# A change to a kernel

A Trainium2 kernel in raw Bass. Each change is traced through the code before it is run; then its result is given, and at the end why.

## The inputs

From the reference program:

~~~python
kernel_name = 'mk_xattn_ffn_d4_seqx_r8_b258b1'
~~~

The reference program's inputs, by name, type and shape:

~~~text
x: float32 [8, 128, 256]
ctx_2048: float32 [8, 128, 256]
L0_ffn_gate_w: float32 [8, 256]
L0_ffn_w13: float32 [8, 512, 256]
L0_ffn_w2: float32 [8, 256, 256]
L0_ffn_sw1: float32 [256, 256]
L0_ffn_sw2: float32 [256, 256]
L0_ffn_sw3: float32 [256, 256]
L0_ffn_expert_bias: float32 [8]
L1_ffn_w1: float32 [1024, 256]
L1_ffn_g1: float32 [256]
L1_ffn_w2: float32 [1024, 256]
L1_ffn_g2: float32 [256]
L1_ffn_w3: float32 [256, 1024]
L1_ffn_g3: float32 [1024]
L2_xattn_ln_w: float32 [256]
L2_xattn_ln_b: float32 [256]
L2_xattn_wq: float32 [2048, 256]
L2_xattn_wq_scale: float32 []
L2_xattn_q_in_scale: float32 [256]
L2_xattn_wqx: float32 [2048, 256]
L2_xattn_wqx_scale: float32 []
L2_xattn_qx_in_scale: float32 [256]
L2_xattn_wk: float32 [1024, 256]
L2_xattn_wk_scale: float32 []
L2_xattn_k_in_scale: float32 [256]
L2_xattn_wv: float32 [1024, 256]
L2_xattn_wv_scale: float32 []
L2_xattn_v_in_scale: float32 [256]
L2_xattn_w_kv_x: float32 [2048, 256]
L2_xattn_qln_w: float32 [128]
L2_xattn_qln_b: float32 [128]
L2_xattn_kln_w: float32 [128]
L2_xattn_kln_b: float32 [128]
L2_xattn_qxln_w: float32 [128]
L2_xattn_qxln_b: float32 [128]
L2_xattn_kxln_w: float32 [128]
L2_xattn_kxln_b: float32 [128]
L2_xattn_wproj: float32 [256, 4096]
L2_xattn_proj_w_scale: float32 []
L2_xattn_proj_in_scale: float32 []
L2_xattn_proj_smooth: float32 [4096]
L2_ffn_positions: int32 [2, 128]
L2_ffn_ln1_w: float32 [256]
L2_ffn_ln2_w: float32 [256]
L2_ffn_q_w: float32 [3072, 256]
L2_ffn_kv_w: float32 [4160, 256]
L2_ffn_o_w: float32 [256, 2048]
L2_ffn_gate_w: float32 [16, 256]
L2_ffn_w1: float32 [16, 352, 256]
L2_ffn_w2: float32 [16, 256, 176]
L2_ffn_sh_gu_w: float32 [704, 256]
L2_ffn_sh_down_w: float32 [256, 352]
L3_xattn_Wq: float32 [256, 2048]
L3_xattn_Wk: float32 [256, 2048]
L3_xattn_Wv: float32 [256, 2048]
L3_xattn_Wo: float32 [2048, 256]
L3_ffn_w_gate: float32 [704, 256]
L3_ffn_w_up: float32 [704, 256]
L3_ffn_w_down: float32 [256, 704]
L3_ffn_up_reorder_index: int32 [256]
L3_ffn_down_reorder_index: int32 [704]
~~~

## The kernel

This version passes the check below. Parts that the changes do not touch are left out, as marked.

~~~python
from contextlib import ExitStack
import numpy as np
import concourse.bass as bass
from concourse import mybir
ALU = mybir.AluOpType
ACT = mybir.ActivationFunctionType
AX = mybir.AxisListType
F32 = mybir.dt.float32
BF16 = mybir.dt.bfloat16
F32R = mybir.dt.float32r
I32 = mybir.dt.int32
U16 = mybir.dt.uint16
P = 128
B = 8
# ... lines 15 to 18 left out
HD = 128
QUADS = NH // 4
def wait(eng, sem, value):
    if isinstance(value, (int, np.integer)) and value <= 0:
        return
    eng.wait_ge(sem, value)
# ... lines 25 to 43 left out
def head_by_head(eng, heads, head):
    def body(b, u, next_one=True):
        for h in range(heads):
# ... lines 47 to 58 left out
def is_zero(b):
    return isinstance(b, int) and b == 0
def quad_before(b, u, i, quads):
    return (b, u, i - 1) if i else (b - 1, 1 - u, quads - 1)
def quad_behind(b, u, i, quads):
    return (b, u, i + 1) if i < quads - 1 else (b + 1, 1 - u, 0)
# ... lines 65 to 137 left out
def normalise_all(nc, G, T, out, eps=1e-5):
# ... lines 139 to 150 left out
        last = dve.tensor_scalar(out[:, b, :], G.x[:, b, :], T.mv[:, b, 0:1], T.rstd[:, b:b + 1],
                                 ALU.subtract, ALU.mult)
# ... lines 153 to 176 left out
        which = list(range(B)[part])
# ... lines 178 to 233 left out
def stage_l0_xattn(nc, G, A, C):
    with ExitStack() as ctx:
# ... lines 236 to 249 left out
        out_ready, added, added_up = T.sem("out_ready"), T.sem("added"), T.sem("added_up")
        scale = D ** -0.5
        SHIFT = 0.125
        with nc.Block() as block:
# ... lines 254 to 328 left out
            def _(pe):
                def scores(b):
                    pe.wait_ge(T.ln_ready, b + 1)
                    wait(pe, probs_ready, b - 1)
                    for c in range(KC):
                        last = nc.tensor.matmul(psS[b % 2][:, c, :], G.ctx[:, b, c * P:(c + 1) * P], q[:, b, :],
                                                start=True, stop=True)
                    last.then_inc(scores_ready, 1)
# ... lines 337 to 345 left out
                scores(0)
                scores(1)
                for b in range(B):
                    if b + 2 < B:
                        scores(b + 2)
# ... lines 351 to 356 left out
def route(nc, order, scores, ranked, rank, gt, eq, before, n_experts):
# ... lines 358 to 363 left out
    order.step(dve.tensor_tensor(eq[:, :, :, :], eq[:, :, :, :],
                                 before[:, :, :].unsqueeze(1).to_broadcast(full), ALU.mult))
    order.step(dve.tensor_tensor(gt[:, :, :, :], gt[:, :, :, :], eq[:, :, :, :], ALU.add))
    order.step(dve.tensor_reduce(rank[:, :, :], gt[:, :, :, :], AX.X, ALU.add))
def stage_l0_ffn(nc, G, A, C):
    with ExitStack() as ctx:
# ... lines 370 to 386 left out
        scores = T.sb("scores", [P, B, E0])
# ... lines 388 to 390 left out
        before = T.sb("before", [P, E0, E0])
# ... lines 392 to 423 left out
        hm_turned, hm_ready, out_ready, added, before_made = (
            T.sem("hm_turned"), T.sem("hm_ready"), T.sem("out_ready"), T.sem("added"), T.sem("before_made"))
# ... lines 426 to 436 left out
        with nc.Block() as block:
# ... lines 438 to 475 left out
            def _(pool):
                nc.gpsimd.memset(before[:, :, :], 1.0).then_inc(before_made, 1)
                pool.wait_ge(before_made, 1)
                nc.gpsimd.affine_select(out=before[:, :, :], in_=before[:, :, :], compare_op=ALU.is_gt, fill=0.0,
# ... lines 480 to 511 left out
            def _(dve):
# ... lines 513 to 538 left out
                o.step(nc.vector.tensor_scalar(scores[:, :, :], scores[:, :, :], 1.0, 0.5, ALU.add, ALU.mult))
                o.step(nc.vector.tensor_tensor(ranked[:, :, :], scores[:, :, :],
                                               ebias[:, :].unsqueeze(1).to_broadcast([P, B, E0]), ALU.add))
                route(nc, o, scores, ranked, rank, gt, eq, before, E0)
# ... lines 543 to 546 left out
                for k in range(TOP0):
                    o.mark(nc.vector.tensor_tensor(own[:, k, :, :], mask[:, k, :, :], scores[:, :, :], ALU.mult))
# ... lines 549 to 604 left out
            def _(act):
# ... lines 606 to 616 left out
                nc.scalar.activation(scores[:, :, :], psO[:, 0:B * E0].rearrange("p (b e) -> p b e", b=B),
# ... lines 618 to 804 left out
def stage_l1_xattn(nc, G, A, V, W):
    with ExitStack() as ctx:
        T = Pool(nc, ctx, "l1a")
        HEADS = 8
        HD = P // HEADS
# ... lines 810 to 828 left out
        turned, pT_ready, pv_done, added = T.sem("turned"), T.sem("pT_ready"), T.sem("pv_done"), T.sem("added")
# ... lines 830 to 835 left out
        with nc.Block() as block:
# ... lines 837 to 907 left out
            def _(act):
                def spread_values():
                    act.wait_ge(zeroed, 1)
                    for s in range(2):
                        heads = lambda t: t.rearrange("p c b (g s k) -> p (c b) g s k", s=2, k=HD)[:, :, :, s, :]
                        nc.scalar.copy(heads(vs[:, s, :, :, :]), heads(G.ctxT[:, :, :, :])).then_inc(vs_made, 1)
# ... lines 914 to 928 left out
            def _(pe):
                def scores(n):
                    b, s, groups = place(n)
                    u = n % 2
                    pe.wait_ge(q_ready, b + 1)
                    pe.wait_ge(ks_ready, b + 1)
                    wait(pe, probs_ready, 2 * (n - 1))
                    for m in range(2):
                        for j, g in enumerate(groups):
                            ins = nc.tensor.matmul(psS[2 * u + j][:, m, :], q[32 * g:32 * g + 32, b, m * P:(m + 1) * P],
                                                   ks[32 * g:32 * g + 32, b, s, :], start=True, stop=True)
                            if m == 1:
                                ins.then_inc(scores_ready, 1)
# ... lines 942 to 963 left out
                scores(0)
                for n in range(N + 3):
                    if n + 1 < N:
                        scores(n + 1)
# ... lines 968 to 975 left out
def stage_l1_ffn(nc, G, A, W, V, I):
    with ExitStack() as ctx:
# ... lines 978 to 1026 left out
        vh_ready, rh_ready, q3_ready, turned3, q3T_ready, out_ready, added = (
            T.sem("vh_ready"), T.sem("rh_ready"), T.sem("q3_ready"), T.sem("turned3"), T.sem("q3T_ready"),
            T.sem("out_ready"), T.sem("added"))
# ... lines 1030 to 1035 left out
        with nc.Block() as block:
# ... lines 1037 to 1077 left out
            def _(dve):
# ... lines 1079 to 1152 left out
                def step(b, u, next_one):
                    gate(b, u)
                    if is_zero(b):
# ... lines 1156 to 1182 left out
            def _(act):
# ... lines 1184 to 1199 left out
                def step(b, u, next_one):
# ... lines 1201 to 1208 left out
                    if not is_zero(b):
# ... lines 1210 to 1228 left out
            def _(pe):
# ... lines 1230 to 1237 left out
                def up_projections(b, u):
                    pe.wait_ge(qT_ready, b + 1)
                    wait(pe, h_ready, b)
                    for j in range(2):
                        if is_zero(b):
# ... lines 1243 to 1257 left out
                def third(b):
                    pe.wait_ge(q3T_ready, b + 1)
                    wait(pe, added, b)
                    if is_zero(b):
# ... lines 1262 to 1280 left out
class Attention:
# ... lines 1282 to 1323 left out
    def scores(self, nc, pe, n, qT, kT, i, mask=None, ident=None):
        wait(pe, self.probs_ready, n)
        if mask is not None:
            nc.tensor.matmul(self.psS[:, :, :], ident, mask, start=True, stop=False)
        for j in range(4):
            h = 4 * i + j
            last = nc.tensor.matmul(self.psS[:, j, :], qT[:, h, :], kT[:, h // self.rep, :],
                                    start=mask is None, stop=mask is None or j == 3)
        last.then_inc(self.scores_ready, 1)
# ... lines 1333 to 1350 left out
GU_PIECES = [(0, 256), (256, 512), (512, I3)]
# ... lines 1352 to 1361 left out
class GatedWeightsPrep:
# ... lines 1363 to 1406 left out
        last = (IC3 - 1) * P
# ... lines 1408 to 1463 left out
    def on_vector(self, dve, G, h, added):
# ... lines 1465 to 1622 left out
class GatedTokens:
    FIRST = 2 * QUADS + 2
    TAKES = len(GU_PIECES)
# ... lines 1626 to 1650 left out
    def at_slot(self, h, lag):
        s, k = divmod(h - self.FIRST - lag, 2 * QUADS)
        return s if k == 0 and 0 <= s < B else None
    def store(self, sp, G, s):
        sp.wait_ge(self.x_final, s + 1)
        sp.dma_start(G.out[s, :, :], G.x[:, s, :]).then_inc(self.stored, 16)
    def on_sync(self, sp, G, A):
        sp.wait_ge(self.stored, 16 * B)
    def on_gpsimd(self, pool, G, s):
        pool.wait_ge(self.var_ready, s + 1)
        wait(pool, self.gu_taken, self.TAKES * s)
        self.nc.gpsimd.tensor_tensor(self.frstd[:, :], self.fve[:, :], G.minus_half[:, 0:1], ALU.pow)\
            .then_inc(self.rstd_ready, 1)
    def x_stats(self, dve, G, s, added):
        nc, o = self.nc, self.o
        dve.wait_ge(added, s + 1)
        o.step(nc.vector.bn_stats(self.fstats[:, :], G.x[:, s, :]))
        o.step(nc.vector.bn_aggr(self.fmv[:, :], self.fstats[:, :]))
        wait(dve, self.rstd_ready, s)
        nc.vector.tensor_scalar(self.fve[:, :], self.fmv[:, 1:2], 1e-5, None, ALU.add).then_inc(self.var_ready, 1)
        o.step(nc.vector.scalar_tensor_tensor(out=self.xm[:, :], in0=G.x[:, s, :], scalar=self.fmv[:, 0:1],
                                              in1=self.W.up_mask[:, :], op0=ALU.subtract, op1=ALU.mult))
        o.step(nc.vector.tensor_reduce(self.amax[:, :], self.xm[:, :], AX.X, ALU.max, apply_absolute_value=True))
        o.step(nc.vector.reciprocal(self.inv[:, :], self.amax[:, :]))
    def x_quantise(self, dve, s):
        nc, o = self.nc, self.o
        o.step(nc.vector.tensor_scalar(self.xm[:, :], self.xm[:, :], self.inv[:, :], FP8_MAX, ALU.mult, ALU.mult))
        wait(dve, self.xq_turned, s)
        fp8_round(nc, o, self.xm[:, :], self.xmagic[:, :], self.xtotal[:, :], self.xq[:, :]).then_inc(self.xq_ready, 1)
    def take(self, dve, s, k):
        nc, o, W = self.nc, self.o, self.W
        ps = self.gu_banks[s][k]
        a, z = GU_PIECES[k]
        if k == 0:
            dve.wait_ge(self.rstd_ready, s + 1)
            o.step(nc.vector.tensor_scalar(self.sx[:, :], self.amax[:, :], self.frstd[:, :], 1.0 / FP8_MAX, ALU.mult, ALU.mult))
            wait(dve, self.silu_ready, s)
        dve.wait_ge(self.gu_ready, self.TAKES * s + k + 1)
        nc.vector.scalar_tensor_tensor(out=self.gate[:, a:z], in0=ps[:, 0:z - a], scalar=self.sx[:, :],
                                       in1=W.gate_row[:, a:z], op0=ALU.mult, op1=ALU.mult)
        nc.vector.tensor_tensor(self.up[:, a:z], ps[:, 256:256 + z - a], W.up_row[:, a:z], ALU.mult)\
            .then_inc(self.gu_taken, 1)
    def hidden(self, dve, s):
        nc, o = self.nc, self.o
        dve.wait_ge(self.gu_taken, self.TAKES * (s + 1))
        dve.wait_ge(self.silu_ready, s + 1)
        o.step(nc.vector.tensor_tensor(self.up[:, :], self.up[:, :], self.silu[:, :], ALU.mult))
        o.step(nc.vector.tensor_reduce(self.tmax[:, :], self.up[:, :], AX.X, ALU.max, apply_absolute_value=True))
        o.mark(nc.vector.reciprocal(self.tinv[:, :], self.tmax[:, :]))
        o.step(nc.vector.tensor_scalar(self.st[:, s % 2:s % 2 + 1], self.tmax[:, :], self.sx[:, :], 1.0 / FP8_MAX, ALU.mult, ALU.mult))
    def quantise(self, dve, s):
        self.level(dve, s)
        self.snap(dve, s)
    def level(self, dve, s):
        nc, o = self.nc, self.o
        o.step(nc.vector.tensor_scalar(self.up[:, :], self.up[:, :], self.tinv[:, :], FP8_MAX, ALU.mult, ALU.mult))
        fp8_level(nc, o, self.up[:, :], self.tmagic[:, :])
    def snap(self, dve, s):
        nc, o = self.nc, self.o
        wait(dve, self.t_turned, s)
        fp8_snap(nc, o, self.up[:, :], self.tmagic[:, :], self.ttotal[:, :], self.tq[:, :]).then_inc(self.tq_ready, 1)
    def finish(self, dve, G, s):
        nc = self.nc
        dve.wait_ge(self.out_ready, s + 1)
        nc.vector.scalar_tensor_tensor(out=self.y[:, :], in0=self.psy[:, 0:D], scalar=self.st[:, s % 2:s % 2 + 1], in1=self.W.down_row[:, :],
                                       op0=ALU.mult, op1=ALU.mult).then_inc(self.y_taken, 1)
        dve.wait_ge(self.y_taken, s + 1)
        nc.vector.tensor_tensor(G.x[:, s, :], G.x[:, s, :], self.y[:, :], ALU.add).then_inc(self.x_final, 1)
    def on_vector(self, dve, G, h, added):
        s = self.at_slot(h, 0)
        if s is not None:
            self.x_stats(dve, G, s, added)
# ... lines 1723 to 1732 stand in the diff
        if s is not None:
            self.level(dve, s)
# ... lines 1735 to 1745 stand in the diff
        for k in range(self.TAKES):
            self.take(dve, B - 2, k)
        self.x_stats(dve, G, B - 1, added)
        self.x_quantise(dve, B - 1)
        self.hidden(dve, B - 2)
        self.quantise(dve, B - 2)
        self.finish(dve, G, B - 3)
        for k in range(self.TAKES):
            self.take(dve, B - 1, k)
        self.finish(dve, G, B - 2)
        self.hidden(dve, B - 1)
        self.quantise(dve, B - 1)
        self.finish(dve, G, B - 1)
    def copy_x(self, act, s):
        act.wait_ge(self.xq_turned, s + 1)
        wait(act, self.gu_ready, self.TAKES * s)
        self.nc.scalar.copy(self.xqT[:, :, :], self.x_banks[s][:, 0:D].rearrange("p (c t) -> p c t", c=KC)).then_inc(self.xqT_ready, 1)
    def silus(self, act, s):
        act.wait_ge(self.gu_taken, self.TAKES * (s + 1))
        self.nc.scalar.activation(self.silu[:, :], self.gate[:, :], ACT.Silu).then_inc(self.silu_ready, 1)
    def copy_t(self, act, s):
        last = IC3 - 1
        act.wait_ge(self.t_turned, s + 1)
        wait(act, self.out_ready, s)
# ... lines 1770 to 1782 stand in the diff
        self.copy_t(act, B - 3)
        self.silus(act, B - 2)
        self.copy_x(act, B - 1)
        self.copy_t(act, B - 2)
        self.silus(act, B - 1)
        self.copy_t(act, B - 1)
    def turn_x(self, pe, G, s):
        pe.wait_ge(self.xq_ready, s + 1)
        wait(pe, self.xqT_ready, s)
        if s < B - 1:
            wait(pe, self.y_taken, s - 1)
            wait(pe, self.gu_taken, self.TAKES * s)
        for c in range(KC):
            last = self.nc.tensor.transpose(self.x_banks[s][:, c * P:(c + 1) * P], self.xq[:, c * P:(c + 1) * P], G.identb[:, :])
        last.then_inc(self.xq_turned, 1)
    def gate_and_up(self, pe, s, k):
        a, z = GU_PIECES[k]
        ps = self.gu_banks[s][k]
        if k == 0:
            pe.wait_ge(self.xqT_ready, s + 1)
            wait(pe, self.gu_taken, self.TAKES * s)
            wait(pe, self.tqT_ready, s - 1)
        for w, at in ((self.W.gateT, 0), (self.W.upT, 256)):
            for c in range(KC):
                last = self.nc.tensor.matmul(ps[:, at:at + z - a], self.xqT[:, c, :], w[:, c, a:z],
                                             start=(c == 0), stop=(c == KC - 1))
        last.then_inc(self.gu_ready, 1)
    def turn_t(self, pe, G, s):
        pe.wait_ge(self.tq_ready, s + 1)
        wait(pe, self.tqT_ready, s)
        if s < B - 2:
            pe.wait_ge(self.gu_taken, self.TAKES * (s + 2))
        for t in range(IC3):
            r = rows3(t)
            last = self.nc.tensor.transpose(self.psb[0:r, t * P:(t + 1) * P], self.tq[:, t * P:t * P + r], G.identb[:, :])
        last.then_inc(self.t_turned, 1)
    def down(self, pe, s):
        pe.wait_ge(self.tqT_ready, s + 1)
        wait(pe, self.y_taken, s)
        for t in range(IC3):
            r = rows3(t)
            last = self.nc.tensor.matmul(self.psy[:, 0:D], self.tqT[0:r, t, :], self.W.downT[0:r, t, :],
# ... lines 1825 to 1840 stand in the diff
    def wait_turned(self, pe, b, i):
        pass
    def end_tensor(self, pe, G):
        self.turn_t(pe, G, B - 3)
        self.down(pe, B - 3)
        self.turn_x(pe, G, B - 1)
        for k in range(self.TAKES):
            self.gate_and_up(pe, B - 1, k)
        self.turn_t(pe, G, B - 2)
        self.down(pe, B - 2)
        self.turn_t(pe, G, B - 1)
        self.down(pe, B - 1)
def fp8_level(nc, order, v, magic):
    order.step(nc.vector.tensor_scalar(magic.bitcast(I32), v.bitcast(I32), EXPONENT, None, ALU.bitwise_and))
    order.step(nc.vector.tensor_scalar(magic, magic, FP8_LEAST, GRID, ALU.max, ALU.mult))
def fp8_snap(nc, order, v, magic, total, dst):
    order.step(nc.vector.tensor_tensor(total, v, magic, ALU.add))
    return nc.vector.tensor_tensor(dst, total, magic, ALU.subtract)
def fp8_round(nc, order, v, magic, total, dst):
    fp8_level(nc, order, v, magic)
    return fp8_snap(nc, order, v, magic, total, dst)
def attention_16(nc, G, A, prefix, weights, scale, causal, residual, side, home, rms_w=None, eps=1e-6, R=None):
    with ExitStack() as ctx:
        T = Pool(nc, ctx, prefix, None if causal else G)
        columns = KC * NH * HD
        wq, wk, wv = (home[:, j * columns:(j + 1) * columns].rearrange("p (c o) -> p c o", c=KC) for j in range(3))
        if causal:
            wo = T.sb("wo", [P, NH, D])
        else:
            wq, wo = R.wq, home[:, 0:NH * D].rearrange("p (h d) -> p h d", h=NH)
        tokens = residual
        L = G.norm
        var_ready, rstd_ready = L.var_ready[prefix], L.rstd_ready[prefix]
        if causal:
            lnw, rrms = G.row, L.rrms
            mask = T.sb("mask", [P, 4, P], BF16)
        xr = T.sb("xr", [P, D])
        xT = [T.sb(f"xT{u}", [P, KC, P]) for u in range(2)]
        qT = [T.sb(f"qT{u}", [P, NH, P]) for u in range(2)]
        kT = [T.sb(f"kT{u}", [P, NH, P]) for u in range(2)]
        v = [T.sb(f"v{u}", [P, NH, HD]) for u in range(2)]
        oT = T.sb("oT", [P, 2, 4, P])
        at = Attention(T, scale)
        psQ = [T.ps(f"psQ{u}", [P, 4, P]) for u in range(3)]
        psY = T.ps("psY", [P, D])
        psX = at.psO[:, 0:KC, :]
        side.place(T, at, psQ)
        wo_loaded = T.sem("wo_loaded")
        loaded = [T.sem(f"loaded{i}") for i in range(QUADS)]
        kv_loaded = [T.sem(f"kv_loaded{u}") for u in range(2)]
        order, x_ready, x_turned, xT_ready = (
            T.sem("order"), T.sem("x_ready"), T.sem("x_turned"), T.sem("xT_ready"))
        q_done, k_done, v_done, q_ready, k_ready, v_ready = (
            T.sem("q_done"), T.sem("k_done"), T.sem("v_done"), T.sem("q_ready"), T.sem("k_ready"), T.sem("v_ready"))
        oT_ready, oT_used, added, mask_made = (
            T.sem("oT_ready"), T.sem("oT_used"), T.sem("added"), T.sem("mask_made"))
        side.added = added
        if causal:
            side.v_done = v_done
        LAST = slice(B - 1, B)
        with nc.Block() as block:
            @block.sync
            def _(sp):
                def columns(i):
                    cols = slice(4 * i * HD, 4 * (i + 1) * HD)
                    for t, src in zip((wq, wk, wv), weights):
                        if len(src.shape) == 4:
                            for c in range(KC):
                                sp.dma_start(t[:, c, cols].rearrange("p (h r) -> p h r", h=4),
                                             src[:, c, 4 * i:4 * (i + 1), :]).then_inc(loaded[i], 16)
# ... lines 1911 to 1917 left out
                if causal:
# ... lines 1919 to 1923 left out
                sp.dma_start(wo[:, :, :], weights[-1]).then_inc(wo_loaded, 16)
                if not causal:
                    for b in range(2, B + 4):
                        if b < B:
                            keys_and_values(b)
                        if b >= 4:
                            side.store(sp, G, b - 4)
                side.on_sync(sp, G, A)
            @block.gpsimd
            def _(pool):
                if causal:
# ... lines 1935 to 1939 left out
                    L.invert(pool, LAST, var_ready, 5, rstd_ready, rms=True)
                    side.on_gpsimd(pool, G, A)
                else:
                    def invert(b):
                        L.invert(pool, slice(b, b + 1), var_ready, b + 1, rstd_ready)
                    R.gather(G, 2)
                    invert(1)
                    R.gather(G, 3)
                    for b in range(B):
                        if b + 2 < B:
                            invert(b + 2)
                        if b > 0:
                            side.on_gpsimd(pool, G, b - 1)
                        if b + 4 < B:
                            pool.wait_ge(R.mixed_first, b + 3)
                            R.gather(G, b + 4)
                    side.on_gpsimd(pool, G, B - 1)
            @block.vector
            def _(dve):
                T.order = o = Order(dve, order)
                def normalise(b):
                    dve.wait_ge(rstd_ready, 1 if b < LAST.start else 2)
                    o.step(nc.vector.tensor_scalar(tokens[:, b, :], G.x[:, b, :], L.mv[:, b, 0:1], L.rstd[:, b:b + 1],
                                                   ALU.subtract, ALU.mult))
                if causal:
                    normalise(0)
                    dve.wait_ge(G.row_loaded, 16)
                def stats(b):
                    if causal or b == 0:
                        return
                    R.mix_on_vector(dve, G, b)
                    dve.wait_ge(R.mixed_first, b + 1)
                    L.variance(dve, o, G.x, slice(b, b + 1), var_ready)
                def scale_tokens(b):
                    wait(dve, x_turned, b)
                    if not causal:
                        dve.wait_ge(rstd_ready, b + 1)
                    if causal:
                        nc.vector.scalar_tensor_tensor(out=xr[:, :], in0=tokens[:, b, :],
                                                       scalar=rrms[:, bass.ds(b, 1)], in1=lnw[:, :],
                                                       op0=ALU.mult, op1=ALU.mult).then_inc(x_ready, 1)
                    else:
                        nc.vector.tensor_scalar(xr[:, :], tokens[:, b, :], column(L.mv, b, 0), column(L.rstd, b),
                                                ALU.subtract, ALU.mult).then_inc(x_ready, 1)
                def copy_tokens(b, u):
                    dve.wait_ge(x_turned, b + 1)
                    wait(dve, v_done if causal else q_done, QUADS * (b - 1))
                    nc.vector.tensor_copy(xT[u][:, :, :], psX[:, :, :]).then_inc(xT_ready, 1)
                def prepare(b, u):
                    stats(b)
                    scale_tokens(b)
                    if causal and b == 0:
                        normalise(1)
                        L.variance(dve, o, G.x, LAST, var_ready, rms_eps=eps)
                    copy_tokens(b, u)
                    if causal and b == 0:
                        for rest in range(2, B):
                            normalise(rest)
                def project(b, u, i):
                    if not causal:
                        return
                    dve.wait_ge(v_done, QUADS * b + i + 1)
                    nc.vector.tensor_copy(v[u][:, 4 * i:4 * i + 4, :], psQ[2][:, :, :]).then_inc(v_ready, 1)
                def copy_values(b, u, i):
                    n = QUADS * b + i
                    dve.wait_ge(at.o_ready, n + 1)
                    wait(dve, oT_used, n - 1)
                    nc.vector.tensor_copy(oT[:, i % 2, :, :], at.psO[:, :, :]).then_inc(oT_ready, 1)
                def add(b):
                    dve.wait_ge(oT_used, QUADS * (b + 1))
# ... lines 2010 to 2018 stand in the diff
                        stats(b + 2)
# ... lines 2020 to 2026 stand in the diff
                        project(*piece)
                    side.on_vector(dve, G, 2 * (QUADS * b + i) + 1, added)
                def finish():
                    copy_values(B - 1, 1, QUADS - 1)
                    add(B - 1)
                    side.end_vector(dve, G, added)
                pipeline(QUADS, prepare, project, quad, lambda: None, finish)
            @block.scalar
            def _(act):
                def project(b, u, i):
                    n = QUADS * b + i
                    act.wait_ge(q_done, n + 1)
                    wait(act, at.scores_ready, QUADS * (b - 1))
                    nc.scalar.copy(qT[u][:, 4 * i:4 * i + 4, :], psQ[0][:, :, :]).then_inc(q_ready, 1)
                    if not causal:
                        return
                    act.wait_ge(k_done, n + 1)
                    nc.scalar.copy(kT[u][:, 4 * i:4 * i + 4, :], psQ[1][:, :, :]).then_inc(k_ready, 1)
                def quad(b, u, i, pieces, more, inputs):
                    at.exponentials(nc, act, QUADS * b + i, i % 2)
                    for piece in pieces:
                        project(*piece)
                    side.on_scalar(act, 2 * (QUADS * b + i))
                    at.copy_turned(nc, act, QUADS * b + i)
                    side.on_scalar(act, 2 * (QUADS * b + i) + 1)
                pipeline(QUADS, lambda b, u: None, project, quad, lambda: None, lambda: side.end_scalar(act))
            @block.tensor
            def _(pe):
                if causal:
                    pe.wait_ge(mask_made, 2)
                def prepare(b, u):
                    pe.wait_ge(x_ready, b + 1)
                    wait(pe, xT_ready, b)
                    for c in range(KC):
                        last = nc.tensor.transpose(psX[:, c, :], xr[:, c * P:(c + 1) * P], G.ident[:, :])
                    last.then_inc(x_turned, 1)
                def project(b, u, i):
                    n = QUADS * b + i
                    if is_zero(b):
                        pe.wait_ge(*((loaded[i], 64) if causal else (R.wq_loaded, 16)))
                    if i == 0:
                        pe.wait_ge(xT_ready, b + 1)
                    banks = ((0, wq, q_done, q_ready), (1, wk, k_done, k_ready)) if causal else ((0, wq, q_done, q_ready),)
                    for bank, w, done, free in banks:
                        wait(pe, free, n)
                        for j in range(4):
                            h = 4 * i + j
                            for c in range(KC):
                                last = nc.tensor.matmul(psQ[bank][:, j, :], w[:, c, h * HD:(h + 1) * HD],
                                                        xT[u][:, c, :], start=(c == 0), stop=(c == KC - 1))
                        last.then_inc(done, 1)
                    if not causal:
                        return
                    wait(pe, v_ready, n)
                    for c in range(KC):
                        last = nc.tensor.matmul(psQ[2][:, :, :], xT[u][:, c, :], wv[:, c, 4 * i * HD:4 * (i + 1) * HD],
                                                start=(c == 0), stop=(c == KC - 1))
                    last.then_inc(v_done, 1)
                def scores(b, u, i):
                    pe.wait_ge(q_ready, QUADS * b + i + 1)
                    if causal:
                        pe.wait_ge(k_ready, QUADS * b + i + 1)
                    elif i == 0:
                        pe.wait_ge(kv_loaded[u], 32 * (b // 2 + 1))
                    at.scores(nc, pe, QUADS * b + i, qT[u], kT[u], i, mask[:, :, :] if causal else None,
                              G.identb[:, :])
                def values(b, u, i):
                    if causal:
                        pe.wait_ge(v_ready, QUADS * b + i + 1)
                    if i == 2 and b < B - 2:
# ... lines 2097 to 2113 stand in the diff
                        values(*before)
# ... lines 2115 to 2131 stand in the diff
S1, S2 = NH * HD, NG * HD
class CondWeights:
    CASTS = [("wk", "L2x_wkT", 0, 2), ("wv", "L2x_wvT", 0, 2), ("wq", "L2x_wqT", 0, 1), ("wq", "L2x_wqT", 1, 2),
             ("wqx", "L2x_wqxT", 0, 1), ("wqx", "L2x_wqxT", 1, 2)] + \
            [("wproj", "L2x_wprojT", 8 * k, 8 * k + 8) for k in range(4)]
    def __init__(self, nc, G, ctx):
        T = Pool(nc, ctx, "cw", G)
        self.wq, self.wqx = T.sb("wq", [P, KC, S1], F32R), T.sb("wqx", [P, KC, S1], F32R)
        self.wk, self.wv = T.sb("wk", [P, KC, S2], F32R), T.sb("wv", [P, KC, S2], F32R)
        self.wproj = T.sb("wproj", [P, 2 * NH, D], BF16)
        self.wkv = T.sb("wkv", [P, KC, 2 * S2])
        self.lnw, self.lnb = T.sb("lnw", [P, D]), T.sb("lnb", [P, D])
        self.in_row = T.sb("in_row", [P, 4, D])
        self.scales = T.sb("scales", [P, 40])
        self.inverse = T.sb("inverse", [P, 40])
        self.wscale = T.sb("wscale", [P, 8])
        self.wsq = T.sb("wsq", [P, 4])
        self.head_w, self.head_b = T.sb("head_w", [P, 4]), T.sb("head_b", [P, 4])
        self.head_ws, self.head_bs = T.sb("head_ws", [P, 4]), T.sb("head_bs", [P, 4])
        self.out_scale = T.sb("out_scale", [P, 1])
        self.rows = nc.dram_tensor("cw_rows", [40, P], F32).ap()
        self.cast = G.cast
        self.consts_made, self.wkv_loaded = T.sem("consts_made"), T.sem("wkv_loaded")
        self.small_loaded, self.inverted, self.rows_stored, self.rows_loaded = (
            T.sem("small_loaded"), T.sem("inverted"), T.sem("rows_stored"), T.sem("rows_loaded"))
        self.SMALL = 16 * (8 + 1 + 2 + 8 + 2)
    def load_small(self, sp, A):
        inc = lambda ins: ins.then_inc(self.small_loaded, 16)
        for j, name in enumerate(("q", "k", "qx", "v")):
            inc(sp.dma_start(self.wscale[:, j:j + 1], row(A[f"L2_xattn_w{name}_scale"], 1)))
            inc(sp.dma_start(self.scales[:, KC * j:KC * (j + 1)], A[f"L2x_{name}_in_col"]))
        inc(sp.dma_start(self.scales[:, 8:40], A["L2x_smooth_col"]))
        inc(sp.dma_start(self.wscale[:, 4:5], row(A["L2_xattn_proj_in_scale"], 1)))
        inc(sp.dma_start(self.wscale[:, 5:6], row(A["L2_xattn_proj_w_scale"], 1)))
        for j, name in enumerate(("q", "k", "qx", "kx")):
            inc(sp.dma_start(self.head_w[:, j:j + 1], A[f"L2_xattn_{name}ln_w"].rearrange("(p a) -> p a", a=1)))
            inc(sp.dma_start(self.head_b[:, j:j + 1], A[f"L2_xattn_{name}ln_b"].rearrange("(p a) -> p a", a=1)))
        inc(sp.dma_start(self.lnw[:, :], row(A["L2_xattn_ln_w"], D)))
        inc(sp.dma_start(self.lnb[:, :], row(A["L2_xattn_ln_b"], D)))
    def load(self, sp, A):
        self.load_small(sp, A)
        sp.wait_ge(self.inverted, 1)
        sp.dma_start(self.rows.rearrange("k p -> p k"), self.inverse[:, :], allow_slow_non_contiguous=True).then_inc(self.rows_stored, 16)
        sp.wait_ge(self.rows_stored, 16)
        sp.dma_start(self.in_row[:, :, :].rearrange("p j d -> p (j d)"),
                     row(self.rows[0:8, :].rearrange("k p -> (k p)"), 4 * D)).then_inc(self.rows_loaded, 16)
        sp.dma_start(self.wkv[:, :, :], A["L2x_wkvT"].rearrange("(c p) o -> p c o", p=P)).then_inc(self.wkv_loaded, 16)
    def invert(self, nc, dve):
        dve.wait_ge(self.small_loaded, self.SMALL)
        nc.vector.reciprocal(self.inverse[:, :], self.scales[:, :]).then_inc(self.inverted, 1)
    def constants(self, nc, pool):
        inc = lambda ins: ins.then_inc(self.consts_made, 1)
        pool.wait_ge(self.small_loaded, self.SMALL)
        inc(nc.gpsimd.tensor_tensor(self.wsq[:, 0:3], self.wscale[:, 0:3], self.wscale[:, 0:3], ALU.mult))
        inc(nc.gpsimd.memset(self.wsq[:, 3:4], 1.0))
        inc(nc.gpsimd.tensor_tensor(self.head_ws[:, 0:3], self.head_w[:, 0:3], self.wscale[:, 0:3], ALU.mult))
        inc(nc.gpsimd.tensor_copy(self.head_ws[:, 3:4], self.head_w[:, 3:4]))
        inc(nc.gpsimd.tensor_copy(self.head_bs[:, :], self.head_b[:, :]))
        inc(nc.gpsimd.tensor_tensor(self.out_scale[:, :], self.wscale[:, 4:5], self.wscale[:, 5:6], ALU.mult))
        pool.wait_ge(self.consts_made, 6)
        for j in (0, 2):
            inc(nc.gpsimd.tensor_scalar(self.head_ws[:, j:j + 1], self.head_ws[:, j:j + 1], HD ** -0.5, None, ALU.mult))
            inc(nc.gpsimd.tensor_scalar(self.head_bs[:, j:j + 1], self.head_bs[:, j:j + 1], HD ** -0.5, None, ALU.mult))
    CONSTS = 10
    def cast_piece(self, pool, A, n):
        name, source, lo, hi = self.CASTS[n]
        dst = {"wk": self.wk, "wv": self.wv, "wq": self.wq, "wqx": self.wqx, "wproj": self.wproj}[name]
        pool.dma_start(dst[:, lo:hi, :], A[source].rearrange("(c p) o -> p c o", p=P)[:, lo:hi, :])\
            .then_inc(self.cast, 16)
class CondInput:
# ... lines 2202 to 2251 left out
def stage_l2_xattn(nc, G, A, W, I):
    with ExitStack() as ctx:
# ... lines 2254 to 2293 left out
        cc_ready, cat_ready, y_done, added = T.sem("cc_ready"), T.sem("cat_ready"), T.sem("y_done"), T.sem("added")
# ... lines 2295 to 2305 left out
        with nc.Block() as block:
# ... lines 2307 to 2573 left out
            def _(pe):
# ... lines 2575 to 2628 left out
                def scores(n):
                    pe.wait_ge(q_copied, n + 1)
                    pe.wait_ge(k_copied, n // 2 + 1)
                    wait(pe, probs_ready, n)
                    for j in range(4):
                        last = nc.tensor.matmul(psS[:, j, :], qT[:, n % 4, j, :], kT[:, n // 2 % 2, 2 * (n % 2) + j // 2, :],
                                                start=True, stop=True)
                    last.then_inc(s_ready, 1)
# ... lines 2637 to 2650 left out
                def output(n):
                    b, i = divmod(n, NQ)
                    pe.wait_ge(cat_ready, n + 1)
                    if i == 0:
                        wait(pe, added, b)
                    for j in range(4):
                        last = nc.tensor.matmul(psY[:, :], catT[:, n % 2, j, :], W.wproj[:, 4 * i + j, :],
                                                start=(i == 0 and j == 0), stop=(i == NQ - 1 and j == 3))
                    last.then_inc(y_done, 1)
                def one(t, n):
# ... lines 2661 to 2665 left out
                    if 0 <= n + 1 < N:
                        scores(n + 1)
# ... lines 2668 to 2675 left out
                    if 0 <= n - 3 < N:
                        output(n - 3)
# ... lines 2678 to 2685 left out
        I = CondInput(nc, ctx, G)
# ... lines 2687 to 2695 left out
class Router:
    VARIANCE, ROWS, TURN, LOGITS, COMPARE, CHOOSE, COUNT, WEIGH = 3, 4, 5, 7, 8, 9, 11, 12
    def __init__(self, nc, ctx, hid, keeper):
# ... lines 2699 to 2702 left out
        self.before, self.above = T.sb("before", [P, E2, E2], BF16), T.sb("above", [P, P], BF16)
        self.numbers, self.scores = T.sb("numbers", [P, E2]), T.sb("scores", [P, E2])
# ... lines 2705 to 2718 left out
    def place(self, bank, temps):
        take = lambda at, n: temps[:, at:at + n]
        self.gt, self.eq = take(0, E2 * E2).rearrange("p (a b) -> p a b", a=E2), \
            take(E2 * E2, E2 * E2).rearrange("p (a b) -> p a b", a=E2)
        at = 2 * E2 * E2
        self.is_kth, self.picked = take(at, TOP2 * E2).rearrange("p (k e) -> p k e", k=TOP2), \
            take(at + TOP2 * E2, TOP2 * E2).rearrange("p (k e) -> p k e", k=TOP2)
        at += 2 * TOP2 * E2
        self.rank, self.where, self.places = take(at, E2), take(at + E2, E2), take(at + 2 * E2, TOP2)
# ... lines 2728 to 2732 left out
    def constants(self, pool, G):
        nc = self.nc
        number_i = G.ctx[:, 0, 0:E2].bitcast(I32)
        nc.gpsimd.memset(self.before[:, :, :], 1.0).then_inc(self.made_bf, 1)
# ... lines 2737 to 2740 left out
        nc.gpsimd.affine_select(out=self.before[:, :, :], in_=self.before[:, :, :], compare_op=ALU.is_gt, fill=0.0, base=0,
# ... lines 2742 to 2789 left out
    def maximum(self, dve, s):
        dve.wait_ge(self.logits_ready, s + 1)
        self.nc.vector.tensor_copy(self.scores[:, :], self.psL).then_inc(self.logits_taken, 1)
        dve.wait_ge(self.logits_taken, s + 1)
        self.nc.vector.tensor_reduce(self.nmax[:, :], self.scores[:, :], AX.X, ALU.max, negate=True).then_inc(self.max_ready, 1)
    def exponential(self, act, s):
        act.wait_ge(self.max_ready, s + 1)
        self.nc.scalar.activation(self.scores[:, :], self.scores[:, :], ACT.Exp, bias=self.nmax[:, :], scale=1.0, accum_out=self.total[:, :])\
            .then_inc(self.exp_ready, 1)
    def compare(self, dve, s):
# ... lines 2800 to 2802 left out
        o.step(nc.vector.tensor_scalar(self.scores[:, :], self.scores[:, :], self.total[:, :], None, ALU.mult))
        full = [P, E2, E2]
        other, own = self.scores[:, :].unsqueeze(1).to_broadcast(full), self.scores[:, :].unsqueeze(2).to_broadcast(full)
        o.mark(nc.vector.tensor_tensor(self.gt, other, own, ALU.is_gt))
        o.step(nc.vector.tensor_tensor(self.eq, other, own, ALU.is_equal))
        o.step(nc.vector.tensor_tensor(self.eq, self.eq, self.before[:, :, :], ALU.mult))
# ... lines 2809 to 2823 left out
    def count(self, pe, G, s, out=None):
# ... lines 2825 to 2828 left out
        last = nc.tensor.matmul(out, G.ones[:, :], self.earlier[:, s % 2, :], start=False, stop=True)
# ... lines 2830 to 2844 left out
    def weigh(self, dve, s):
# ... lines 2846 to 2848 left out
        o.step(nc.vector.tensor_tensor(self.picked, self.is_kth, self.scores[:, :].unsqueeze(1).to_broadcast(full), ALU.mult))
# ... lines 2850 to 2856 left out
    def on_vector(self, dve, G, h):
        s = self.in_slot(h, self.WEIGH)
        if s is not None:
            self.weigh(dve, s)
        s = self.in_slot(h, self.COUNT)
        if s is not None:
            self.assign(dve, s)
        s = self.in_slot(h, self.TURN)
        if s is not None:
            self.copy_turned(dve, G, s)
        s = self.in_slot(h, self.LOGITS)
        if s is not None:
            self.maximum(dve, s)
        s = self.in_slot(h, self.COMPARE)
        if s is not None:
            self.compare(dve, s)
        s = self.in_slot(h, self.CHOOSE)
        if s is not None:
            self.choose(dve, s)
        s = self.in_slot(h, self.ROWS)
        if s is not None:
            self.rows(dve, G, s)
        s = self.in_slot(h, self.VARIANCE)
        if s is not None:
            self.variance(dve, s)
# ... lines 2882 to 2925 left out
class PrepAndRoutes:
    def __init__(self, nc, G, W, R, W2):
        self.prep, self.routes, self.W2, self.G = GatedWeightsPrep(nc, W, G), R, W2, G
# ... lines 2929 to 2940 left out
    def on_vector(self, dve, G, h, added):
        if h == self.routes.LOGITS + 8:
            dve.wait_ge(self.prep.hots_ready, 5)
        self.routes.on_vector(dve, G, h)
        self.prep.on_vector(dve, G, h, added)
# ... lines 2946 to 2962 left out
def moe_16(nc, G, A, routes, W2, R):
    with ExitStack() as ctx:
# ... lines 2965 to 3012 left out
        with nc.Block() as block:
# ... lines 3014 to 3154 left out
            def _(act):
# ... lines 3156 to 3160 left out
                def take(i):
                    act.wait_ge(down_done, AHEAD + i + 1)
                    wait(act, stored[i % NY], 16 * (i // NY))
                    nc.scalar.copy(yg[i % NY][:, :], psY[result_at(AHEAD + i) % 2][:, 0:D]).then_inc(yg_ready, 1)
                for m in range(UNITS + 2):
# ... lines 3166 to 3169 left out
                    if m >= 2 and tile_at(m - 2) is not None:
                        take(tile_at(m - 2))
# ... lines 3172 to 3284 left out
def stages_l2_ffn_l3(nc, G, A):
    with ExitStack() as ctx:
# ... lines 3287 to 3290 left out
        G.slot_of, G.weight_of = routes.slot_of, routes.weight_of
        home = T.sb("home", [P, 3 * KC * NH * HD])
        W2 = ExpertWeights(nc, ctx, home, G)
        heads = lambda ap: ap.rearrange("(c p) o -> p c o", p=P)
        ROPE = 64
        qw = A["L2f_qT"].rearrange("(c p) (h r) -> p c h r", p=P, h=NH)[:, :, :, 0:HD]
        kv = heads(A["L2f_kvT"])
        weights = [qw, kv[:, :, 0:NH * HD], kv[:, :, NH * HD:2 * NH * HD], heads(A["L2f_oT"])]
# ... lines 3299 to 3316 left out
        G = Pool(nc, ctx, "g")
        G.x = G.sb("x", [P, B, D])
        G.ctx = G.sb("ctx", [P, B, D])
        G.ctxT = G.sb("ctxT", [P, KC, B, P])
        G.ident = G.sb("ident", [P, P])
        G.identb = G.sb("identb", [P, P], BF16)
        G.ones = G.sb("ones", [P, P])
        G.kT_ctx = nc.dram_tensor("kT_ctx", (B, HD, NH, P), F32).ap()
        G.v_ctx = nc.dram_tensor("v_ctx", (B, P, NH, HD), F32).ap()
        G.rows = nc.dram_tensor("rows", (ROWS, D), F32).ap()
        G.cast = G.sem("cast")
        G.minus_half = G.sb("minus_half", [P, B])
        G.parity = G.sb("parity", [P, 2])
        G.row, G.row_loaded = G.sb("row", [P, D]), G.sem("row_loaded")
        G.norm = NextNorm(nc, G)
        G.loaded = G.sem("loaded")
        G.out = out
# ... lines 3334 to 3403 left out
~~~

## The check

Each version is built for the chip and then run in the instruction-level simulator with its race detector on. The run must end, and the outputs must be finite and agree with the reference within bounds. A version can fail by a data race, a semaphore race, a deadlock, NaN or inf, wrong values, a read of memory that it has not written, or a refusal by the build. The simulator fills memory that was never written with NaN and refuses most reads of bytes that still belong to an earlier tile.

## Change 1, to the kernel above

~~~diff
--- before.py
+++ after.py
@@ -1723,10 +1723,10 @@
         s = self.at_slot(h, 9)
         if s is not None:
             self.hidden(dve, s)
-        s = self.at_slot(h, 2)
+        s = self.at_slot(h, 1)
         if s is not None:
             self.x_quantise(dve, s)
-        s = self.at_slot(h, 19)
+        s = self.at_slot(h, 18)
         if s is not None:
             self.finish(dve, G, s)
         s = self.at_slot(h, 12)
@@ -1735,11 +1735,11 @@
         s = self.at_slot(h, 13)
         if s is not None:
             self.snap(dve, s)
-        s = self.at_slot(h, 6)
+        s = self.at_slot(h, 5)
         if s is not None:
             self.take(dve, s, 0)
             self.take(dve, s, 1)
-        s = self.at_slot(h, 7)
+        s = self.at_slot(h, 6)
         if s is not None:
             self.take(dve, s, 2)
     def end_vector(self, dve, G, added):
@@ -1770,13 +1770,13 @@
         self.nc.scalar.copy(self.tqT[:, 0:last, :], self.psb[:, 0:last * P].rearrange("p (t k) -> p t k", k=P))
         self.nc.scalar.copy(self.tqT[0:TAIL3, last, :], self.psb[0:TAIL3, last * P:IC3 * P]).then_inc(self.tqT_ready, 1)
     def on_scalar(self, act, h):
-        s = self.at_slot(h, 4)
+        s = self.at_slot(h, 3)
         if s is not None:
             self.copy_x(act, s)
-        s = self.at_slot(h, 7)
+        s = self.at_slot(h, 6)
         if s is not None:
             self.silus(act, s)
-        s = self.at_slot(h, 16)
+        s = self.at_slot(h, 15)
         if s is not None:
             self.copy_t(act, s)
     def end_scalar(self, act):
@@ -1825,16 +1825,16 @@
                                          start=(t == 0), stop=(t == IC3 - 1))
         last.then_inc(self.out_ready, 1)
     def on_tensor(self, pe, G, h):
+        s = self.at_slot(h, 15)
+        if s is not None:
+            self.turn_t(pe, G, s)
         s = self.at_slot(h, 16)
         if s is not None:
-            self.turn_t(pe, G, s)
-        s = self.at_slot(h, 17)
-        if s is not None:
             self.down(pe, s)
-        s = self.at_slot(h, 4)
+        s = self.at_slot(h, 3)
         if s is not None:
             self.turn_x(pe, G, s)
-        s = self.at_slot(h, 5)
+        s = self.at_slot(h, 4)
         if s is not None:
             for k in range(self.TAKES):
                 self.gate_and_up(pe, s, k)
@@ -2010,9 +2010,12 @@
                     nc.vector.tensor_tensor(residual[:, b, :], residual[:, b, :], psY[:, :], ALU.add)\
                         .then_inc(added, 1)
                 def quad(b, u, i, pieces, more, inputs):
+                    h = 2 * (QUADS * b + i)
                     at.maxima(nc, dve, QUADS * b + i, i % 2)
                     if i == 1 and not is_zero(b):
                         add(b - 1)
+                    if not causal:
+                        side.on_vector(dve, G, h, added)
                     if not (is_zero(b) and i == 0):
                         copy_values(*quad_before(b, u, i, QUADS))
                     if i == 0 and inputs:
@@ -2020,7 +2023,8 @@
                     if i == 2 and inputs:
                         scale_tokens(b + 2)
                     at.normalise(nc, dve, QUADS * b + i, i % 2)
-                    side.on_vector(dve, G, 2 * (QUADS * b + i), added)
+                    if causal:
+                        side.on_vector(dve, G, h, added)
                     if i == 2 and inputs:
                         copy_tokens(b + 2, u)
                     for piece in pieces:
@@ -2097,17 +2101,21 @@
                         pe.wait_ge(xT_ready, b + 3)
                     side.wait_turned(pe, b, i)
                     at.values(nc, pe, QUADS * b + i, v[u], i, oT_ready, QUADS * b + i)
-                def output(b, u, i):
+                def output(b, u, i, heads):
                     n = QUADS * b + i
-                    pe.wait_ge(oT_ready, n + 1)
-                    if is_zero(b) and i == 0:
-                        pe.wait_ge(wo_loaded, 16)
-                    if i == 0:
-                        wait(pe, added, b)
-                    for j in range(4):
+                    if heads.start == 0:
+                        pe.wait_ge(oT_ready, n + 1)
+                        if is_zero(b) and i == 0:
+                            pe.wait_ge(wo_loaded, 16)
+                        if i == 0:
+                            wait(pe, added, b)
+                    for j in heads:
                         last = nc.tensor.matmul(psY[:, :], oT[:, i % 2, j, :], wo[:, 4 * i + j, :],
                                                 start=(i == 0 and j == 0), stop=(i == QUADS - 1 and j == 3))
-                    last.then_inc(oT_used, 1)
+                    if heads.stop == 4:
+                        last.then_inc(oT_used, 1)
+                OUTPUT_FIRST = range(0, 4) if causal else range(0, 2)
+                OUTPUT_REST = range(OUTPUT_FIRST.stop, 4)
                 def quad(b, u, i, pieces, more, inputs):
                     before = None if is_zero(b) and i == 0 else quad_before(b, u, i, QUADS)
                     if before:
@@ -2115,17 +2123,21 @@
                     side.on_tensor(pe, G, 2 * (QUADS * b + i))
                     for piece in pieces:
                         project(*piece)
+                    if more and not causal:
+                        scores(*quad_behind(b, u, i, QUADS))
                     if before:
-                        output(*before)
+                        output(*before, OUTPUT_FIRST)
                     side.on_tensor(pe, G, 2 * (QUADS * b + i) + 1)
                     if i == 2 and inputs:
                         prepare(b + 2, u)
                     at.turn(nc, pe, QUADS * b + i, i % 2, G.ident[:, :])
-                    if more:
+                    if more and causal:
                         scores(*quad_behind(b, u, i, QUADS))
+                    if before and OUTPUT_REST:
+                        output(*before, OUTPUT_REST)
                 def finish():
                     values(B - 1, 1, QUADS - 1)
-                    output(B - 1, 1, QUADS - 1)
+                    output(B - 1, 1, QUADS - 1, range(0, 4))
                     side.end_tensor(pe, G)
                 pipeline(QUADS, prepare, project, quad, lambda: scores(0, 0, 0), finish)
 NG = 8
~~~

### Trace

1. The hunks in order.
- `GatedTokens.on_vector`: `x_quantise` lag 2→1, `finish` 19→18, `take` 0 and 1 6→5, `take` 2 7→6. These touch `xq`, `gate`, `up`, `sx`, the `gu_banks`, `gu_taken`, `y_taken`. `end_vector` is only context.
- `on_scalar`: `copy_x` 4→3, `silus` 7→6, `copy_t` 16→15.
- `on_tensor`: `turn_t` 16→15, `down` 17→16, `turn_x` 4→3, `gate_and_up` 5→4.
- Vector `quad` in `attention_16`: for not causal, the even side call moves ahead of `copy_values` and `at.normalise`.
- `output` takes a range of heads; the wait stands at head 0 and the `oT_used` increment at head 3.
- Tensor `quad`: for not causal, `scores` of the next quad comes before `output`, and heads 2 and 3 of `output` come after `at.turn`. `finish` passes `range(0, 4)`.

2. Constants. `wproj` has `2 * NH` rows, and `CASTS` fills rows 0 to 31, so NH = 16 and `QUADS` = 4. B = 8, `FIRST` = 10, and each token takes 8 slots. Slots run h = 0..63, the last being `side.on_vector(dve, G, 2 * (QUADS * b + i) + 1, added)` with b = 7, i = 3. An event of lag L for token s fires at h = 10 + 8s + L.

3. Does the early `scores` close a cycle? In quad n the tensor queue waits `probs_ready` >= n+1 there. Whether that count rises in the exponentials or in the normalise is left out. Taking the later, the vector queue must first pass `maxima(n)`, perhaps `add(b - 1)`, the even side call, `copy_values(n-1)`, which needs `values(n-1)`, issued at the start of the same tensor quad, and perhaps `stats(b + 2)` or `scale_tokens(b + 2)`. `add(b - 1)` in quad 4b+1 needs `oT_used` >= 4b, whose last increment now ends tensor quad 4b, behind `turn(4b)`. `turn(4b)` needs quad 4b's vector work. No cycle shows.

4. Does the split `output` lose an order? The `psY` group for i = 0..3 keeps j in order 0..3; start stays at (0, 0) and stop at (3, 3). The matmuls between go to other tiles. `prepare` overwrites `psX`, which is `at.psO`, and still follows head 0's `pe.wait_ge(oT_ready, n + 1)`. `copy_values` reuses `oT[:, i % 2]` only after `wait(dve, oT_used, n - 1)`, and the increment rides on head 3. In the causal case `OUTPUT_REST` is an empty range and is skipped, so that order is as before.

5. Middle trip of the side pipeline, s = 3. Vector: `x_stats(3)` 34, `hidden(2)` and `x_quantise(3)` 35, `finish(1)` 36, `level(2)` 38, `snap(2)` and `take(3, 0/1)` 39, `take(3, 2)` 40. Tensor: `turn_t(1)` 33, `down(1)` 34, `turn_x(3)` 37, `gate_and_up(3)` 38. Scalar: `copy_t(1)` 33, `copy_x(3)` 37, `silus(3)` 40. The sequence per queue equals the old one.
- `x_stats(3)` is in quad 17, i = 1; `add(3)` stands just before the moved side call, so `added` >= 4 can be met.
- `turn_x(3)` waits `y_taken` >= 2 from `finish(1)`, an even call in quad 18; `turn_x` is the odd call of that quad. Met.
- `turn_t(1)` waits `gu_taken` >= 9 from `take(2, 2)` at 32, the even call of quad 16; `turn_t` is odd there. Met.
- `silus(3)` at 40 waits `gu_taken` >= 12 from the even vector call of the same quad, which needs only `maxima(20)`. Met.
The steady state holds.

6. Last trips: does each loop event still stop where the end lists begin?
- Tensor: `gate_and_up(6)` at 14 + 48 = 62 is in the loop; `turn_t(5)` at 65, `down(5)` at 66 and `turn_x(7)` at 69 are out. `end_tensor` begins with `turn_t(B - 3)`. It fits.
- Scalar: `copy_x(6)` at 61 is in; `silus(6)` at 64 and `copy_t(5)` at 65 are out. The end list begins with `copy_t(B - 3)`, then `silus(B - 2)`. It fits.
- Vector: `x_quantise(6)` at 59 is in, `x_quantise(7)` at 67 out; `finish(4)` at 60 in, `finish(5)` at 68 out; `hidden(5)` 59, `level(5)` 62, `snap(5)` 63 in. `take(6, 2)` is at 16 + 48 = 64, out.
- `take(6, 0)` and `take(6, 1)`: at 15 + 48 = 63, in. With lag 6 they fell at 64, out.
Yet the end list still opens with `for k in range(self.TAKES): self.take(dve, B - 2, k)`, k = 0, 1, 2 with B - 2 = 6. Pieces 0 and 1 of token 6 are taken twice.

7. Counts of `gu_taken`. Tokens 0..5 give 18. Slot 63 raises it to 20. In the end list `take(6, 0)` makes 21, `take(6, 1)` 22, `take(6, 2)` 23. The waits for all of token 6 ask for `TAKES * 7` = 21, so they pass after the repeated piece 0, with piece 1 being rewritten and piece 2 not yet taken.

8. Who passes early?
- Scalar `silus(6)`: `act.wait_ge(self.gu_taken, self.TAKES * (s + 1))`, then `nc.scalar.activation(self.silu[:, :], self.gate[:, :], ACT.Silu)` reads the whole gate row. The vector queue then still writes `gate[:, 256:512]` and `gate[:, 512:I3]` with out `self.gate[:, a:z]`. Does anything else order them? Before `silus(6)` the scalar queue has `copy_t(5)`, waiting `t_turned` >= 6 and `out_ready` >= 5; `turn_t(5)` waits `gu_taken` >= 21, the same early count. Nothing there waits for 22 or 23.
- Tensor `turn_t(5)`: 5 < B - 2, so it waits for 21, then writes `psb`. Where `psb` lies is set in left-out lines; the wait suggests a shared bank with the `gu_banks`, but that is not needed.
- Vector `hidden(6)` waits for `silu_ready` >= 7, which comes from the early activation.
The gate read and the gate writes are on two engines with separate queues, and the Trainium skill's overview says engines synchronise only through semaphores. This pair has no order.

9. Could it be another class first? The repeated takes wait on counts already met: `gu_ready` 19 and 20, `rstd_ready` 7, `silu_ready` 6. No hang arises; extra counts only let waits pass sooner. All `gu_taken` increments sit on the vector queue, so the count meeting 21 is a fixed one, simply the wrong one. Wrong gate values for token 6 in piece 2 would follow, since the old token's row may be read, but the unordered access is met with the read itself. `gate` was written earlier, so no NaN.

10. Weighing: the reordering of scores, output and the side call closes. The lag change to 5 lets slot 63 do work that `end_vector` repeats, and `silus(6)` can read `gate` while the vector engine writes it. That holds on every schedule as a missing order, so the forecast is a data race, with wrong values behind it.

Verdict before the run: it fails with a data race (chance of passing: 4 in 100).

### Result

The version failed with a data race.

~~~text
RaceCondition: Single-core race (core 0)
READ(l3a_gate) without proper synchronization with prior op WRITE(l3a_gate) which is DVE instruction #3751, but this READ is only synchronized with DVE instructions through #3750.
Prior Instruction I-22527 : DVE TensorScalarPtr wait:S[l3a_gu_ready]>=20 out=[dt.float32@l3a_gate_set+256:[[704, 128], [1, 256]]] in=[dt.float32@l3a_psQ1_set:[[512, 128], [1, 256]], dt.float32@l3a_sx_set:[[1, 128], [1, 1]], dt.float32@gw_gate_row_set+256:[[704, 128], [1, 256]]] op0=AluOpType.mult reverse0=False op1=AluOpType.mult reverse1=False apply_transpose=False is_tensor_scalar_addr=False is_scalar_tensor_tensor=True is_tensor_tensor_scan=False negate_second_output=False 
Current Instruction I-23018 : ACT Activation wait:S[l3a_gu_taken]>=21 out=[dt.float32@l3a_silu_set:[[704, 128], [1, 704]]] in=[dt.float32@l3a_gate_set:[[704, 128], [1, 704]], 0, 1, 0] func=ActivationFunctionType.Silu  update:S[l3a_silu_ready]++1
~~~

## Trying a fix

Steps 6 to 8 found this: DVE #3751, waiting `l3a_gu_ready` >= 20, is the repeated `take(6, 1)`; the ACT read waiting `l3a_gu_taken` >= 21 is `silus(6)`. The repair must leave only piece 2 of token `B - 2` in `end_vector`, which keeps the new lags.

~~~diff
--- before.py
+++ after.py
@@ -1744,6 +1744,5 @@
             self.take(dve, s, 2)
     def end_vector(self, dve, G, added):
-        for k in range(self.TAKES):
-            self.take(dve, B - 2, k)
+        self.take(dve, B - 2, 2)
         self.x_stats(dve, G, B - 1, added)
         self.x_quantise(dve, B - 1)
~~~

Slot 63 raises `gu_taken` to 20 and the end list's piece 2 makes it 21, so `silus(6)`, `turn_t(5)` and `hidden(6)` wait for all three pieces; token 7 ends at 24. The end lists of the other queues already fit. A second fault could hide in the tail, where left-out bank placement lets token 7 use other banks, but the order of events there equals the old one, so a pass is likely. Chance of passing: 92 in 100.

The patched version passed the check.

The run confirms that the kernel with the new lags and one take per piece of token 6 passes in the simulator; it was not run on a chip. The patch cures the fault and gives up no overlap and no part of the change. No hunk was run alone, so none is proven by itself. "The order of events there equals the old one" holds for the side events only: `copy_values` and `add(B - 1)` now stand between pieces 1 and 2 of token 6.

## Why change 1 failed

A wait for a count names no producer: 21 means all of token 6 only while each piece raises `gu_taken` once. With lag 6, pieces 0 and 1 fell at slot 64, outside the loop, and the list in `end_vector` took them once. With lag 5 they fall at slot 63, inside the loop, and the unchanged list takes them again.

The Trainium skill's architecture overview says that engines synchronise only through semaphores. A chip has the same missing order, and `silus` could read piece 2 before token 6's values are there (not run).

The trace in hindsight. The forecast was right, by the real cause. Step 6 decided it, and steps 7 and 8 carried it to the early count and the unordered read; these steps hold, and the recounts agree with the message. Step 5 says of the even vector call with `take(3, 2)` that it needs only `maxima(20)`. That is false: the take also waits for `gu_ready` >= 12, from `gate_and_up(3)` at slot 38, in the quad before. The wait of `silus(3)` can still be met. Step 3 rested on left-out lines for `probs_ready` and for what `at.turn` waits for, step 4 on left-out lines for the tiles of the matmuls between the two halves of `output`, and step 8 left the place of `psb` open. The patched version settles, for the simulator, that the reordered scores, the split `output` and the moved side call close together. That piece 2 would give wrong values remains not run.

To carry over. When the lags of a software pipeline are shortened, recompute for each event the last token that still falls inside the loop and compare it with the hand-written tail; a repeated step that raises a counting semaphore also inflates its count, so later waits on it can pass too soon.
